# A change to a kernel

A Trainium2 kernel in raw Bass. Each change is traced through the code before it is run; then its result is given, and at the end why.

## The inputs

From the reference program:

~~~python
kernel_name = 'mk_vit_tower_d1_tok_img4096_r4_6351e1'
~~~

The reference program's inputs, by name, type and shape:

~~~text
x: float32 [32, 128, 64, 2]
L0_tok_log_dt: float32 [128]
L0_tok_B: float32 [128, 64, 2]
L0_tok_inv_A_real: float32 [128, 64]
L0_tok_A_imag: float32 [128, 64]
L0_attn_weight: float32 [1024, 1024]
L0_attn_bias: float32 [1024]
L0_ffn_W: float32 [1024, 1024]
L0_ffn_b: float32 [1024]
L0_ffn_A: float32 [4, 8, 1024]
L0_ffn_Bm: float32 [4, 1024, 8]
L0_ffn_Wr: float32 [4, 1024]
~~~

## The kernel

This version passes the check below. Parts that the changes do not touch are left out, as marked.

~~~python
from contextlib import ExitStack
from math import factorial, log, pi
import concourse.bass as bass
from concourse import mybir
F32 = mybir.dt.float32
F32R = mybir.dt.float32r
F16 = mybir.dt.float16
BF16 = mybir.dt.bfloat16
U32 = mybir.dt.uint32
ALU = mybir.AluOpType
ACT = mybir.ActivationFunctionType
AX = mybir.AxisListType
P = 128
C, H, N = 32, 128, 64
L = 1024
E, R = 4, 8
ER = E * R
G = ER + E
KB = L // P
HT = 8
TT = HT * C
TILES = H // HT
SUB = TT // P
HS = P // C
KL = 3 * ER + 2
HALF = L // 2
# ... lines 27 to 36 left out
LN2_HI = 0.693359375
LN2_LO = LN2 - LN2_HI
EXPS = 14
# ... lines 40 to 46 stand in the diff
PRE = EXPS + 40
def at_least(engine, semaphore, value):
    if isinstance(value, int) and value <= 0:
        return
    engine.wait_ge(semaphore, value)
def program(nc, x, log_dt, B, inv_A_real, A_imag, attn_w, attn_b, ffn_w, ffn_b, lora_a, lora_b,
            gate_w, out):
    with ExitStack() as ctx:
        def sb(name, shape, dt=F32):
            return ctx.enter_context(nc.sbuf_tensor(name, shape, dt))
        def sem(name):
            return ctx.enter_context(nc.semaphore(name))
# ... lines 59 to 63 left out
        lb = sb("lb", [KL, L], F32R)
        ident = sb("ident", [P, P])
        steps_b = sb("steps_b", [P, P])
        steps_a = sb("steps_a", [P, NA])
        half_pi = sb("half_pi", [P, 1])
        quarter = sb("quarter", [P, 1])
        eps = sb("eps", [P, 1])
        ones = sb("ones", [P, 2])
        q1 = sb("q1", [P, KB, H])
        q2 = sb("q2", [P, KB, H])
        z_re = sb("z_re", [P, H])
# ... lines 75 to 81 stand in the diff
        unscale = sb("unscale", [P, 2])
        x_raw = sb("x_raw", [P, SUB, 2, 2 * N])
        x_t = sb("x_t", [P, 2, TT])
        phase = sb("phase", [P, HT, P])
        decay = sb("decay", [P, HT, P])
        turn_u = sb("turn_u", [P, 2, HT, P])
# ... lines 88 to 93 left out
        h2_tok = sb("h2_tok", [P, SUB, L])
        xn = sb("xn", [P, L])
        x2 = sb("x2", [P, SUB, L])
        result = sb("result", [P, SUB, L])
        junk = sb("junk", [P, L], BF16)
        stat_1 = sb("stat_1", [P, 8])
        stat_2 = sb("stat_2", [P, 8])
# ... lines 101 to 103 left out
        lora_split = sb("lora_split", [P, KL], F32R)
        lora_t = sb("lora_t", [KL, P], F32R)
        params = sb("params", [P, 1280])
        spare = sb("spare", [P, L])
        stage = sb("stage", [P, KB, L])
        wg_hi, wg_lo = wg[:, :, 0, :], wg[:, :, 1, :]
        proj = params[:, 1100:1100 + G]
        turn, u = turn_u[:, 0, :, :], turn_u[:, 1, :, :]
        x2_tok = stage[:, KB - 2, :]
        def by_token(buffer, part):
            return buffer.bitcast(F16).rearrange("p (s l) -> p s l", s=2)[:, part, :]
        def x1_part(part):
            return x1[:, :].bitcast(F16).rearrange("p (s k t) -> p s k t", s=2, k=KB)[:, part, :, :]
        def x2_part(i, part):
            return x2[:, i, :].bitcast(F16).rearrange("p (s k t) -> p s k t", s=2, k=KB)[:, part, :, :]
        ps_g1 = ctx.enter_context(nc.psum_tensor("ps_g1", [P, 2, HALF], F32))
        ps_g2 = ctx.enter_context(nc.psum_tensor("ps_g2", [P, 2, HALF], F32))
        ps_a = ctx.enter_context(nc.psum_tensor("ps_a", [P, 2, HALF], F32))
        ps_x = ctx.enter_context(nc.psum_tensor("ps_x", [P, HALF], F32))
        ps_p = ctx.enter_context(nc.psum_tensor("ps_p", [P, HALF], F32))
        def whole(ps):
            return ps[:, :, :].rearrange("p a b -> p (a b)")
# ... lines 126 to 133 left out
        s_pre_pe = sem("prologue_pe_done")
        s_q = sem("q_copied")
        s_wload = [sem(f"weight_block_loaded_{n}") for n in range(2 * KB)]
# ... lines 137 to 142 stand in the diff
        s_wt = sem("attn_weight_block_transposed")
        s_wf, s_wf_0 = sem("ffn_weight_transposed"), sem("first_ffn_rows_transposed")
        s_power = sem("weight_power_done")
        s_whi = sem("weight_hi_done")
        s_wlo = sem("weight_lo_done")
# ... lines 148 to 151 left out
        s_lbn = sem("lora_b_split")
        s_lbt = sem("lora_b_transposed")
        s_lb_sb = sem("lora_b_copied")
# ... lines 155 to 162 stand in the diff
        s_decay = sem("decay_ready")
        s_sin = sem("sines_ready")
        s_u = sem("u_ready")
# ... lines 166 to 171 left out
        s_ssq1, s_ssq2 = sem("square_sum1_ready"), sem("square_sum2_ready")
        s_log1, s_log2 = sem("log_var1_ready"), sem("log_var2_ready")
        s_y1, s_y2 = sem("rstd_guess1_ready"), sem("rstd_guess2_ready")
        s_nw1, s_nw2 = sem("newton1_done"), sem("newton2_done")
        s_xn1, s_xn2 = sem("normalised1_ready"), sem("normalised2_ready")
        s_hi1, s_hi2 = sem("x1_hi_ready"), sem("x2_hi_ready")
        s_lo1, s_lo2 = sem("x1_lo_ready"), sem("x2_lo_ready")
        s_x1, s_x2 = sem("x1_transposed"), sem("x2_transposed")
        s_g1 = sem("attn_product_done")
        s_h2 = sem("h2_ready")
# ... lines 182 to 195 left out
        attn_slots = [h2_tok[:, 0, :], h2_tok[:, 1, :], xn[:, :], x2[:, 0, :], x2[:, 1, :], result[:, 0, :],
                      result[:, 1, :], spare[:, :]]
        wg_rows, wg_norm_rows = spare[0:G, :], x1[0:G, :]
        def raw_block(n):
            return attn_slots[n] if n < KB else stage[:, n - KB, :]
# ... lines 201 to 207 stand in the diff
        def ffn_split(n, part):
            if n < KB + 2:
                return by_token((h2_tok, x2)[n - KB][:, 1, :], part)
            return by_token(stage[:, n - KB - 2, :], part)
        def ffn_columns(n, part):
            return (wf_hi, wf_lo)[part][:, :, (n - KB) * P:(n - KB + 1) * P]
        def split_done(n):
            return SPLITS.index(n) + 1
        area = {"y": y[:, :], "x1_tok": x1_tok[:, :], "params": params[:, :], "x1": x1[:, :],
                "m": m[:, :, :, :].rearrange("p a b c -> p (a b c)"),
# ... lines 218 to 252 left out
        lbn = params[:, KB * ER:KB * (ER + KL)].bitcast(F32R).rearrange("p (a b) -> p a b", b=KL)
# ... lines 254 to 262 left out
        def _(sp):
# ... lines 264 to 271 left out
            def turn_weights(first, end):
                for n in range(first, end):
                    for part, ready in enumerate((s_whi, s_wlo)):
                        sp.wait_ge(ready, split_done(n))
                        sp.dma_start_transpose(ffn_columns(n, part), ffn_split(n, part))\
                            .then_inc(s_wf_0 if n == KB else s_wf, 16)
            def turn_x1(t, i):
                at_least(sp, s_g1, 2 * t + i)
                sp.wait_ge(s_hi1, 2 * t + i + 1)
                sp.dma_start_transpose(x1_part(0), by_token(x1_tok[:, :], 0)).then_inc(s_x1, 16)
                sp.wait_ge(s_lo1, 2 * t + i + 1)
                sp.dma_start_transpose(x1_part(1), by_token(x1_tok[:, :], 1)).then_inc(s_x1, 16)
            def turn_x2(t, i):
                at_least(sp, s_g2, 2 * t + i - 1)
                sp.wait_ge(s_hi2, 2 * t + i + 1)
                sp.dma_start_transpose(x2_part(i, 0), by_token(x2_tok, 0)).then_inc(s_x2, 16)
                sp.wait_ge(s_lo2, 2 * t + i + 1)
                sp.dma_start_transpose(x2_part(i, 1), by_token(x2_tok, 1)).then_inc(s_x2, 16)
# ... lines 290 to 297 left out
            for n in range(KB):
                sp.dma_start(raw_block(n), attn_rows[n]).then_inc(s_wload[n], 16)
            load_x(0)
            sp.dma_start(bias_bc[:, :], attn_b.unsqueeze(0).broadcast_to((P, L))).then_inc(s_bias, 16)
            for n in range(KB, 2 * KB):
                sp.dma_start(raw_block(n), ffn_rows[n - KB]).then_inc(s_wload[n], 16)
# ... lines 304 to 308 left out
                             lora_b[:, j * P:(j + 1) * P, :].rearrange("e p r -> p e r")).then_inc(s_lb, 16)
            sp.dma_start(lbb, ffn_b.rearrange("(j p) -> p j", p=P),
                         allow_slow_non_contiguous=True).then_inc(s_lb, 16)
# ... lines 312 to 327 stand in the diff
                    if i == 0 and t + 2 < TILES:
                        load_x(t + 2)
                    if (t, i) != (TILES - 1, 1):
                        turn_x1(*after(t, i))
                    turn_x2(t, i)
            t = TILES - 1
            store(t, 0)
            for o in range(2):
                sp.wait_ge(s_result_last, o + 1)
                for q in range(HS if o == 0 else 2):
                    sp.dma_start(out_rows[HT * t + HS + q, :, o * HALF:(o + 1) * HALF],
                                 result[q * C:(q + 1) * C, 1, o * HALF:(o + 1) * HALF]).then_inc(s_out[1], 16)
            sp.wait_ge(s_out[0], 64 * TILES)
            sp.wait_ge(s_out[1], 64 * (TILES - 1) + 128)
        @block.tensor
        def _(pe):
            def turn_x(T):
                pe.wait_ge(s_x, 64 * T + 64)
                at_least(pe, s_xt_sb, T)
                for part in range(2):
                    for i in range(SUB):
                        rows = x_raw[:, i, :, :].rearrange("p d (n r) -> p r (d n)", r=2)[:, part, :]
                        mm = pe.transpose(ps_x[:, part * TT + i * P:part * TT + (i + 1) * P], rows,
                                          ident[:, :])
                mm.then_inc(s_xt, 1)
            def s4(T, i):
                if isinstance(T, int) and (T, i) == (0, 0):
                    pe.wait_ge(s_u_0, 1)
                else:
                    pe.wait_ge(s_u, T + 1)
                pe.wait_ge(s_m, 2 * T + i + 1)
                at_least(pe, s_xn1, 2 * T + i)
                for a in range(KB):
                    for q in range(HS):
# ... lines 362 to 372 stand in the diff
            def attn(t, i):
                pe.wait_ge(s_x1, 32 * (2 * t + i + 1))
                at_least(pe, s_h2, 2 * t + i)
                attn_part(t, i, range(KB)).then_inc(s_g1, 1)
            def add_squares(rows, ps_low, ps_high, first, last):
                for k in range(KB):
                    part = rows[:, k * P:(k + 1) * P]
                    mm = pe.matmul((ps_low, ps_high)[k // 4][:, k % 4 * P:(k % 4 + 1) * P], part, part,
                                   start=first and k % 4 == 0, stop=last and k % 4 == 3)
                return mm
            def square_attn(first, end):
                for n in range(first, end):
                    pe.wait_ge(s_wload[n], 16)
                    mm = add_squares(raw_block(n), ps_g2[:, 0, :], ps_g2[:, 1, :], n == 0, n == KB - 1)
                if end == KB:
                    mm.then_inc(s_norm, 1)
            def square_ffn(first, end):
                for n in range(first, end):
                    pe.wait_ge(s_wload[n], 16)
                    add_squares(raw_block(n), ps_x, ps_p, n == KB, False)
# ... lines 393 to 395 left out
            def turn_weight(n):
                for ps, ks in attn_pieces(n):
                    for k in range(ks.start, ks.stop):
                        mm = pe.transpose(ps[:, (k - ks.start) * P:(k - ks.start + 1) * P],
                                          raw_block(n)[:, k * P:(k + 1) * P], ident[:, :])
                mm.then_inc(s_wt, 1)
            def project(t, i):
# ... lines 403 to 405 left out
                for k in range(KB):
                    pe.matmul(ps_p[:, 0:2 * G], x2_hi[:, k, :], wg[:, k, :, :].rearrange("p a b -> p (a b)"),
                              start=k == 0, stop=False)
                    mm = pe.matmul(ps_p[:, 0:G], x2_lo[:, k, :], wg_hi[:, k, :], start=False, stop=k == KB - 1)
                mm.then_inc(s_proj, 1)
            def ffn_part(t, i, ks):
# ... lines 412 to 419 left out
            def turn_lora(t, i):
                pe.wait_ge(s_soft, 6 * (2 * t + i) + 6)
                pe.transpose(ps_p[0:KL, P:2 * P], lora_split[:, :].bitcast(F32), ident[:, :])\
                    .then_inc(s_lora_t, 1)
            def ffn_end(t, i):
                pe.wait_ge(s_lora_sb, 2 * t + i + 1)
                for o in range(2):
                    mm = pe.matmul(ps_g2[:, o, :], lora_t[:, :], lb[:, o * HALF:(o + 1) * HALF],
                                   start=False, stop=True)
                mm.then_inc(s_g2, 1)
            def turn_lora_a():
                pe.wait_ge(s_wg, 32)
                for k in range(KB):
                    mm = pe.transpose(ps_p[:, k * G:(k + 1) * G], wg_rows[:, k * P:(k + 1) * P], ident[0:G, 0:G])
# ... lines 434 to 442 stand in the diff
            pe.wait_ge(s_const, 3)
            pe.wait_ge(s_pre_dve, EXPS + 1)
            pe.transpose(ps_p[:, 0:P], zr.rearrange("p a b -> p (a b)"), ident[:, :]).then_inc(s_pre_pe, 1)
            pe.wait_ge(s_pre_dve, EXPS + 8)
            pe.transpose(ps_a[:, 0, 0:P], zt.rearrange("p a b -> p (a b)"), ident[:, :]).then_inc(s_pre_pe, 1)
            square_attn(2, KB)
            turn_x(0)
            pe.wait_ge(s_pre_act, 6)
            for first, dst, ready in ((0, ps_g1, PRE - 1), (N, ps_a, PRE)):
                pe.wait_ge(s_pre_dve, ready)
                for a in range(KB):
                    mm = pe.transpose(dst[:, a // 4, (a % 4) * P:(a % 4 + 1) * P], qn[:, a, first:first + 2 * N],
                                      ident[:, :])
                mm.then_inc(s_pre_pe, 1)
# ... lines 457 to 459 left out
            pe.wait_ge(s_pre_act, 3)
            square_ffn(KB, KB + 2)
            pe.wait_ge(s_diag, 1)
# ... lines 463 to 515 stand in the diff
            t = TILES - 1
            step(t, 0)
            attn(t, 1)
            project(t, 0)
            ffn_part(t, 0, range(0, 6))
            turn_lora(t, 0)
            ffn_part(t, 0, range(6, KB))
            ffn_end(t, 0)
            project(t, 1)
            pe.wait_ge(s_h2, 2 * TILES)
            for o in range(2):
# ... lines 527 to 533 left out
                pe.wait_ge(s_lora_sb, 2 * TILES)
                pe.matmul(ps_g1[:, o, :], lora_t[:, :], lb[:, cols], start=False, stop=True).then_inc(s_g2_last, 1)
        @block.scalar
        def _(act):
            def copy_x(T):
                act.wait_ge(s_xt, T + 1)
                at_least(act, s_terms, 4 * T)
# ... lines 541 to 566 stand in the diff
                act.preload_act_table_set("natural_log_exp_and_others")
            def square_1(T, i):
                act.wait_ge(s_nm1, 2 * T + i + 1)
                act.activation(junk[:, :], whole(ps_a), ACT.Square, bias=stat_1[:, 1:2],
                               accum_out=stat_1[:, 2:3]).then_inc(s_ssq1, 1)
            def square_2(t, i):
                act.wait_ge(s_nm2, 2 * t + i + 1)
                act.activation(junk[:, :], h2_tok[:, i, :], ACT.Square, bias=stat_2[:, 1:2],
                               accum_out=stat_2[:, 2:3]).then_inc(s_ssq2, 1)
            def rstd_guess(T, i, stat, ready, log, done):
                act.wait_ge(ready, 2 * T + i + 1)
                act.activation(stat[:, 3:4], stat[:, 2:3], ACT.Ln, bias=eps[:, :], scale=1 / L).then_inc(log, 1)
                act.wait_ge(log, 2 * T + i + 1)
                act.activation(stat[:, 4:5], stat[:, 3:4], ACT.Exp, scale=-0.5).then_inc(done, 1)
            def high_1(T, i):
                act.wait_ge(s_xn1, 2 * T + i + 1)
                at_least(act, s_x1, 32 * (2 * T + i))
                act.activation(by_token(x1_tok[:, :], 0), y[:, :], ACT.Copy).then_inc(s_hi1, 1)
            def high_2(t, i):
                act.wait_ge(s_xn2, 2 * t + i + 1)
                at_least(act, s_x2, 32 * (2 * t + i))
                act.activation(by_token(x2_tok, 0), xn[:, :], ACT.Copy).then_inc(s_hi2, 1)
            def gate_exp(t, i):
# ... lines 590 to 595 stand in the diff
                    act.wait_ge(s_wt, n + 1)
                    for ps, ks in attn_pieces(n):
                        a = act.activation(attn_columns(n, 0, ks), ps.rearrange("p (k o) -> p k o", o=P), ACT.Copy,
                                           scale=scale[:, 0:1])
                    a.then_inc(s_whi, 1)
            def ffn_hi(*blocks):
                for n in blocks:
                    act.wait_ge(s_power, 10)
                    if n < KB + 2:
                        act.wait_ge(s_wt, (2, 5)[n - KB])
                    else:
                        act.wait_ge(s_wlo, split_done(n - 2))
                    act.activation(ffn_split(n, 0), raw_block(n), ACT.Copy, scale=scale[:, 1:2]).then_inc(s_whi, 1)
            act.preload_act_table_set("exp_and_others")
            act.wait_ge(s_fill, 1)
            act.wait_ge(s_small, 64)
            act.wait_ge(s_pre_dve, EXPS + 1)
            act.activation(th, zr[:, 0, :], ACT.Tanh, scale=0.5).then_inc(s_pre_act, 1)
            act.activation(ex, zr[:, 0, :], ACT.Exp).then_inc(s_pre_act, 1)
            act.wait_ge(s_pre_pe, 1)
            act.activation(z_re[:, :], ps_p[:, 0:P], ACT.Copy).then_inc(s_pre_act, 1)
# ... lines 617 to 620 left out
            act.activation(wexp, wexp, ACT.Exp).then_inc(s_pre_act, 1)
# ... lines 622 to 625 left out
            act.activation(cs, ph_k, ACT.Sin, bias=half_pi[:, :], scale=-BELOW_TWO_PI).then_inc(s_pre_act, 1)
            act.wait_ge(s_pre_pe, 2)
            act.activation(z_turn[:, :], ps_a[:, 0, 0:P], ACT.Copy).then_inc(s_pre_act, 1)
# ... lines 629 to 635 left out
            act.activation(q1[:, :, :].rearrange("p a b -> p (a b)"), whole(ps_g1), ACT.Copy).then_inc(s_q, 1)
            act.wait_ge(s_pre_pe, 4)
            act.activation(q2[:, :, :].rearrange("p a b -> p (a b)"), whole(ps_a), ACT.Copy).then_inc(s_q, 1)
            sines(0)
            first_decays(1)
            act.wait_ge(s_bias_dve, 1)
            act.activation(bias_bc[:, :], bias_bc[:, :], ACT.Identity, bias=bias_stat[:, 1:2],
                           accum_out=bias_stat[:, 2:3]).then_inc(s_bias_act, 1)
# ... lines 644 to 691 stand in the diff
                square_2(t, i)
# ... lines 693 to 699 stand in the diff
            t = TILES - 1
            step(t, 0, False)
            square_2(t, 1)
            rstd_guess(t, 1, stat_2, s_ssq2, s_log2, s_y2)
            gate_exp(t, 0)
            high_2(t, 1)
            gate_exp(t, 1)
# ... lines 707 to 711 left out
        def _(pool):
# ... lines 713 to 715 left out
                               pattern=[[-1, P]], channel_multiplier=1).then_inc(s_const, 1)
            pool.iota(steps_a[:, 2:NA], pattern=[[P, KB]], base=0, channel_multiplier=0,
# ... lines 718 to 741 stand in the diff
            def link(op, *args, **kwargs):
                at_least(dve, s_pre_dve, done[0])
# ... lines 744 to 822 left out
            def round_turns(T):
                dve.wait_ge(s_quarter, T + 1)
                dve.tensor_scalar(turn[:, :, :], phase[:, :, :], MAGIC, MAGIC, ALU.add, ALU.subtract)\
                    .then_inc(s_round, 1)
                dve.wait_ge(s_round, T + 1)
                dve.tensor_tensor(turn[:, :, :], turn[:, :, :], phase[:, :, :], ALU.subtract).then_inc(s_frac, 1)
            def make_u(T):
                dve.wait_ge(s_sin, T + 1)
                dve.wait_ge(s_decay, T + 1)
                at_least(dve, s_s4, 2 * T)
                dve.tensor_tensor(u[:, :, :], decay[:, :, :], turn[:, :, :], ALU.mult).then_inc(s_u, 1)
            def make_first_u(half):
                heads = slice(HS * half, HS * half + HS)
                dve.wait_ge(s_sin, 1)
                dve.wait_ge((s_decay_0, s_decay)[half], 1)
                dve.tensor_tensor(u[:, heads, :], decay[:, heads, :], turn[:, heads, :], ALU.mult)\
                    .then_inc((s_u_0, s_u)[half], 1)
            def make_m(T, i):
# ... lines 841 to 845 left out
                for part, dst in enumerate((m[:, i, :, :], m_im[:, :, :])):
# ... lines 847 to 850 left out
                    if isinstance(T, int) and J == 0:
                        dve.wait_ge(s_q, part + 1)
# ... lines 853 to 856 left out
            def keep_h(T, i):
                J = 2 * T + i
                dve.wait_ge(s_s4, J + 1)
                dve.scalar_tensor_tensor(out=h_tok[:, i, :], in0=whole(ps_a), scalar=1.0, in1=bias_bc[:, :],
                                         op0=ALU.mult, op1=ALU.add, accum_out=stat_1[:, 0:1]).then_inc(s_htok, 1)
                dve.wait_ge(s_htok, J + 1)
                dve.tensor_scalar(stat_1[:, 1:2], stat_1[:, 0:1], -1 / L, bias_stat[:, 3:4], ALU.mult, ALU.add)\
                    .then_inc(s_nm1, 1)
# ... lines 865 to 876 left out
            def normalise_1(T, i):
                J = 2 * T + i
                newton(J, stat_1, s_y1, s_nw1)
                at_least(dve, s_lo1, J)
                dve.tensor_scalar(y[:, :], whole(ps_a), stat_1[:, 1:2], stat_1[:, 7:8],
                                  ALU.add, ALU.mult).then_inc(s_xn1, 1)
            def low_1(T, i):
                dve.wait_ge(s_hi1, 2 * T + i + 1)
# ... lines 885 to 895 stand in the diff
                dve.tensor_scalar(stat_2[:, 1:2], stat_2[:, 0:1], -1 / L, None, ALU.mult).then_inc(s_nm2, 1)
            def normalise_2(t, i):
                j = 2 * t + i
                newton(j, stat_2, s_y2, s_nw2)
                at_least(dve, s_lo2, j)
                dve.tensor_scalar(xn[:, :], h2_tok[:, i, :], stat_2[:, 1:2], stat_2[:, 7:8], ALU.add, ALU.mult)\
                    .then_inc(s_xn2, 1)
            def low_2(t, i):
                dve.wait_ge(s_hi2, 2 * t + i + 1)
                at_least(dve, s_x2, 32 * (2 * t + i))
                dve.tensor_tensor(by_token(x2_tok, 1), xn[:, :], by_token(x2_tok, 0), ALU.subtract)\
                    .then_inc(s_lo2, 1)
            def gate_begin(t, i):
# ... lines 909 to 914 left out
                dve.tensor_reduce(stat_g[:, 0:1], proj[:, ER:G], AX.X, ALU.max).then_inc(s_soft, 1)
# ... lines 916 to 918 left out
            def gate_end(t, i):
# ... lines 920 to 930 left out
                dve.tensor_copy(lora_split[:, 0:2 * ER].rearrange("p (a b) -> p a b", a=2),
                                lora[:, :].unsqueeze(1).broadcast_to((P, 2, ER))).then_inc(s_soft, 1)
# ... lines 933 to 935 left out
            def copy_lora(t, i):
                dve.wait_ge(s_lora_t, 2 * t + i + 1)
                at_least(dve, s_g2, 2 * t + i)
                dve.tensor_copy(lora_t[:, :], ps_p[0:KL, P:2 * P]).then_inc(s_lora_sb, 1)
            def finish(t, i):
                dve.wait_ge(s_g2, 2 * t + i + 1)
                at_least(dve, s_out[i], 64 * t)
                dve.scalar_tensor_tensor(out=result[:, i, :], in0=whole(ps_g2), scalar=unscale[:, 1:2],
                                         in1=h2_tok[:, i, :], op0=ALU.mult, op1=ALU.add).then_inc(s_result, 1)
            def weight_norms(k, pieces):
                dve.wait_ge(s_norm, k + 1)
# ... lines 947 to 959 stand in the diff
                dve.wait_ge(s_wall, k + 2)
                dve.tensor_scalar(pw, top[:, k, 1:2], 1e-30, None, ALU.max).then_inc(s_power, 1)
# ... lines 962 to 971 left out
            def attn_lo(*blocks):
                for n in blocks:
                    dve.wait_ge(s_whi, split_done(n))
                    for ps, ks in attn_pieces(n):
                        a = dve.scalar_tensor_tensor(out=attn_columns(n, 1, ks),
                                                     in0=ps.rearrange("p (k o) -> p k o", o=P), scalar=scale[:, 0:1],
                                                     in1=attn_columns(n, 0, ks), op0=ALU.mult, op1=ALU.subtract)
                    a.then_inc(s_wlo, 1)
            def ffn_lo(*blocks):
                for n in blocks:
                    dve.wait_ge(s_whi, split_done(n))
                    dve.scalar_tensor_tensor(out=ffn_split(n, 1), in0=raw_block(n), scalar=scale[:, 1:2],
                                             in1=ffn_split(n, 0), op0=ALU.mult, op1=ALU.subtract).then_inc(s_wlo, 1)
# ... lines 985 to 991 left out
            def split_lora_b():
# ... lines 993 to 998 left out
                dve.tensor_copy(lbn[:, :, KL - 2:KL - 1], lbb.unsqueeze(2)).then_inc(s_lbn, 1)
# ... lines 1000 to 1013 left out
            dve.wait_ge(s_bias_dve, 2)
            keep_h(0, 0)
# ... lines 1016 to 1065 stand in the diff
                keep_h(*n)
                if following:
                    make_m(t + 1, i)
                normalise_1(*n)
                if waves:
                    round_turns(t + 1)
                low_1(*n)
                if waves:
                    make_u(t + 1)
                keep_h2(t, i)
                gate_begin(*b)
                normalise_2(t, i)
# ... lines 1078 to 1084 stand in the diff
            step(t, 0, False, False)
            finish(t - 1, 1)
            keep_h2(t, 1)
            gate_begin(t, 0)
            normalise_2(t, 1)
            gate_end(t, 0)
# ... lines 1091 to 1100 left out
def kernel(**inputs):
# ... lines 1102 to 1112 left out
    result = run_bass_kernel_spmd(nc, [arrays], core_ids=[0])
    return result.results[0]["out"]
~~~

## The check

Each version is built for the chip and then run in the instruction-level simulator with its race detector on. The run must end, and the outputs must be finite and agree with the reference within bounds. A version can fail by a data race, a semaphore race, a deadlock, NaN or inf, wrong values, a read of memory that it has not written, or a refusal by the build. The simulator fills memory that was never written with NaN and refuses most reads of bytes that still belong to an earlier tile.

## Change 1, to the kernel above

~~~diff
--- before.py
+++ after.py
@@ -40,7 +40,7 @@
 NOT_SIGN = 0x7FFFFFFF
 EXPONENT = 0x7F800000
 ROOT = 2.0 ** 64
-SPLITS = (0, 1, 2, 3, 8, 4, 9, 5, 6, 10, 7, 11, 12, 13, 14, 15)
+SPLITS = (0, 1, 2, 3, 4, 5, 6, 7, 8, 9, 10, 11, 12, 13, 14, 15)
 BELOW_PI = 3.1415925
 BELOW_TWO_PI = 6.283185
 NA = KB + 2
@@ -75,7 +75,7 @@
         z_turn = sb("z_turn", [P, H])
         bias_bc = sb("bias_bc", [P, L])
         bias_stat = sb("bias_stat", [P, 4])
-        norms = sb("norms", [P, 4])
+        norms = sb("norms", [P, 8])
         top = sb("top", [P, 2, 2])
         power = sb("power", [P, 2])
         scale = sb("scale", [P, 2])
@@ -137,6 +137,7 @@
         s_wg = sem("lora_a_loaded")
         s_wgn = sem("lora_a_loaded_for_norm")
         s_norm = sem("weight_squares_summed")
+        s_rows = sem("weight_row_squares_summed")
         s_diag = sem("weight_norms_read")
         s_top = sem("weight_top_over_blocks")
         s_wall = sem("weight_top_over_partitions")
@@ -155,8 +156,6 @@
         s_x = sem("x_loaded")
         s_xt = sem("x_transposed")
         s_xt_sb = sem("x_transposed_copied")
-        s_phase = sem("phase_ready")
-        s_arg = sem("exponent_ready")
         s_quarter = sem("quarter_turn_added")
         s_round = sem("whole_turns_ready")
         s_frac = sem("turn_fractions_ready")
@@ -201,7 +200,7 @@
         def attn_columns(n, part, ks):
             return (wa_hi, wa_lo)[part][:, ks, n * P:(n + 1) * P]
         def attn_pieces(n):
-            ps = (ps_g1, ps_g2, ps_g1, ps_g2, ps_a, None, ps_g2, None)[n]
+            ps = (ps_g1, ps_g2, ps_g1, ps_g2, ps_g2, None, ps_g2, None)[n]
             if ps is None:
                 return [(ps_x[:, :], slice(0, 4)), (ps_p[:, :], slice(4, KB))]
             return [(whole(ps), slice(0, KB))]
@@ -312,16 +311,16 @@
             sp.wait_ge(s_norm, 2)
             turn_x1(0, 0)
             load_x(1)
-            turn_weights(KB, KB + 3)
+            turn_x1(0, 1)
+            turn_weights(KB, KB + 1)
             sp.wait_ge(s_wt, KB)
             load_lora_a(wg_rows, s_wg)
-            turn_weights(KB + 3, KB + 4)
-            turn_x1(0, 1)
-            turn_weights(KB + 4, 2 * KB)
+            turn_weights(KB + 1, KB + 5)
             turn_x2(0, 0)
+            turn_weights(KB + 5, 2 * KB)
             load_x(2)
+            turn_x2(0, 1)
             turn_x1(1, 0)
-            turn_x2(0, 1)
             for t in range(1, TILES):
                 for i in range(SUB):
                     store(t - 1, i)
@@ -362,11 +361,11 @@
                         mm = pe.matmul(ps_a[q * C:(q + 1) * C, a // 4, (a % 4) * P:(a % 4 + 1) * P],
                                        m[:, i, q, a * C:(a + 1) * C], u[:, HS * i + q, :], start=True, stop=True)
                 mm.then_inc(s_s4, 1)
-            def attn_part(t, i, ks, halves=(0, 1)):
+            def attn_part(t, i, ks, halves=(0, 1), ps=ps_g1):
                 for k in ks:
                     for part, ws in ((0, wa_hi), (0, wa_lo), (1, wa_hi)):
                         for o in halves:
-                            mm = pe.matmul(ps_g1[:, o, :], x1_part(part)[:, k, :], ws[:, k, o * HALF:(o + 1) * HALF],
+                            mm = pe.matmul(ps[:, o, :], x1_part(part)[:, k, :], ws[:, k, o * HALF:(o + 1) * HALF],
                                            start=k == 0 and part == 0 and ws is wa_hi,
                                            stop=k == KB - 1 and part == 1)
                 return mm
@@ -434,9 +433,10 @@
                 mm.then_inc(s_wg_t, 1)
             def turn_lora_b():
                 pe.wait_ge(s_lbn, 3)
+                pe.wait_ge(s_h2, 1)
                 for o in range(2):
                     for j in range(4):
-                        mm = pe.transpose(ps_g2[0:KL, o, j * P:(j + 1) * P], lbn[:, 4 * o + j, :].bitcast(F32),
+                        mm = pe.transpose(ps_g1[0:KL, o, j * P:(j + 1) * P], lbn[:, 4 * o + j, :].bitcast(F32),
                                           ident[:, :])
                     mm.then_inc(s_lbt, 1)
             square_attn(0, 2)
@@ -463,53 +463,59 @@
             turn_weight(1)
             pe.wait_ge(s_q, 2)
             s4(0, 0)
-            square_ffn(KB + 2, 2 * KB)
+            square_ffn(KB + 2, KB + 4)
             square_lora_a()
             pe.wait_ge(s_wlo, split_done(0))
             turn_weight(2)
             pe.wait_ge(s_wlo, split_done(1))
             turn_weight(3)
-            pe.wait_ge(s_xn1, 1)
+            pe.wait_ge(s_wlo, split_done(3))
             turn_weight(4)
             pe.wait_ge(s_diag, 2)
             turn_weight(5)
             pe.wait_ge(s_x1, 32)
-            pe.wait_ge(s_wlo, split_done(3))
             attn_part(0, 0, range(0, 1), (0,))
+            pe.wait_ge(s_wlo, split_done(4))
             turn_weight(6)
-            attn_part(0, 0, range(1, 5), (0,))
-            pe.wait_ge(s_wlo, split_done(4))
+            attn_part(0, 0, range(1, 2), (0,))
             s4(0, 1)
-            attn_part(0, 0, range(5, KB), (0,))
             pe.wait_ge(s_wlo, split_done(5))
             turn_weight(7)
+            attn_part(0, 0, range(2, KB), (0,))
             pe.wait_ge(s_wlo, split_done(7))
             attn_part(0, 0, range(KB), (1,)).then_inc(s_g1, 1)
             turn_x(1)
             turn_lora_a()
-            attn(0, 1)
+            pe.wait_ge(s_x1, 64)
+            attn_part(0, 1, range(KB), ps=ps_g2).then_inc(s_g1, 1)
             turn_lora_b()
-            s4(1, 0)
             pe.wait_ge(s_wg_hi, 1)
             pe.wait_ge(s_wg_lo, 1)
             project(0, 0)
             pe.wait_ge(s_lb_sb, 2)
             pe.wait_ge(s_wf_0, 32)
             pe.wait_ge(s_wf, 32 * (KB - 1))
-            ffn_part(0, 0, range(0, 6))
-            turn_lora(0, 0)
-            ffn_part(0, 0, range(6, KB))
-            ffn_end(0, 0)
+            pe.wait_ge(s_h2, 2)
+            def ffn(t, i):
+                ffn_part(t, i, range(0, 6))
+                turn_lora(t, i)
+                ffn_part(t, i, range(6, KB))
+                ffn_end(t, i)
             def step(t, i):
                 b = before(t, i)
                 s4(*after(t, i))
                 attn(t, i)
                 project(*b)
-                ffn_part(*b, range(0, 6))
-                turn_lora(*b)
-                ffn_part(*b, range(6, KB))
-                ffn_end(*b)
-            with pe.Fori(1, TILES - 1) as t:
+                ffn(*b)
+            ffn(0, 0)
+            s4(1, 0)
+            project(0, 1)
+            ffn(0, 1)
+            turn_x(2)
+            s4(1, 1)
+            attn(1, 0)
+            step(1, 1)
+            with pe.Fori(2, TILES - 1) as t:
                 turn_x(t + 1)
                 step(t, 0)
                 step(t, 1)
@@ -541,26 +547,21 @@
                 act.activation(x_t[:, :, :].rearrange("p a b -> p (a b)"), ps_x[:, :], ACT.Copy)\
                     .then_inc(s_xt_sb, 1)
             def phases(T):
+                at_least(act, s_frac, T)
                 for k in range(HT):
                     a = act.activation(phase[:, k, :], steps_b[:, :], ACT.Identity,
-                                       scale=z_turn[:, T * HT + k:T * HT + k + 1], bias=quarter[:, :])
+                                       scale=z_turn[:, bass.ds(T * HT + k, 1)], bias=quarter[:, :])
                 a.then_inc(s_quarter, 1)
             def first_decays(half):
                 for k in range(HS * half, HS * half + HS):
                     a = act.activation(decay[:, k, :], steps_b[:, :], ACT.Exp, scale=z_re[:, k:k + 1])
                 a.then_inc((s_decay_0, s_decay)[half], 1)
-            def second_decays():
-                act.wait_ge(s_u, 1)
+            def decays(T):
+                act.wait_ge(s_u, T)
                 for k in range(HT):
-                    a = act.activation(decay[:, k, :], steps_b[:, :], ACT.Exp, scale=z_re[:, HT + k:HT + k + 1])
+                    a = act.activation(decay[:, k, :], steps_b[:, :], ACT.Exp,
+                                       scale=z_re[:, bass.ds(T * HT + k, 1)])
                 a.then_inc(s_decay, 1)
-            def quarters(T):
-                act.wait_ge(s_phase, T - 1)
-                act.activation(phase[:, :, :], phase[:, :, :], ACT.Identity, bias=quarter[:, :])\
-                    .then_inc(s_quarter, 1)
-            def decays(T):
-                act.wait_ge(s_arg, T - 1)
-                act.activation(decay[:, :, :], decay[:, :, :], ACT.Exp).then_inc(s_decay, 1)
             def sines(T):
                 act.wait_ge(s_frac, T + 1)
                 act.activation(turn[:, :, :], turn[:, :, :], ACT.Sin, scale=-BELOW_TWO_PI).then_inc(s_sin, 1)
@@ -590,6 +591,12 @@
                 act.wait_ge(s_soft, 6 * (2 * t + i) + 2)
                 act.activation(gates[:, :], proj[:, ER:G], ACT.Exp, scale=unscale[:, 1:2], bias=stat_g[:, 1:2],
                                accum_out=stat_g[:, 2:3]).then_inc(s_gexp, 1)
+            def square_rows(*blocks):
+                for n in blocks:
+                    act.wait_ge(s_wload[n], 16)
+                    at_least(act, s_rows, n - KB - KB // 2)
+                    act.activation(junk[:, :], raw_block(n), ACT.Square,
+                                   accum_out=norms[:, n - KB:n - KB + 1]).then_inc(s_rows, 1)
             def attn_hi(*blocks):
                 for n in blocks:
                     act.wait_ge(s_power, 5)
@@ -644,48 +651,48 @@
             attn_hi(0, 1)
             square_1(0, 0)
             rstd_guess(0, 0, stat_1, s_ssq1, s_log1, s_y1)
+            square_rows(12, 13)
             high_1(0, 0)
             attn_hi(2, 3)
-            ffn_hi(8)
-            attn_hi(4)
-            ffn_hi(9)
-            attn_hi(5, 6)
-            act.wait_ge(s_frac, 1)
-            phases(1)
+            square_rows(14, 15)
+            attn_hi(4, 5)
+            act.wait_ge(s_rows, KB // 2)
             square_1(0, 1)
             rstd_guess(0, 1, stat_1, s_ssq1, s_log1, s_y1)
-            ffn_hi(10)
-            attn_hi(7)
+            attn_hi(6, 7)
             high_1(0, 1)
-            ffn_hi(11, 12)
+            ffn_hi(8, 9, 10)
             copy_x(1)
-            second_decays()
             square_2(0, 0)
             rstd_guess(0, 0, stat_2, s_ssq2, s_log2, s_y2)
-            ffn_hi(13, 14, 15)
+            ffn_hi(11, 12)
             act.wait_ge(s_wlo, split_done(14))
             high_2(0, 0)
-            sines(1)
+            ffn_hi(13, 14, 15)
             act.wait_ge(s_wg_t, 1)
             act.activation(wg_hi, ps_p[:, 0:KB * G].rearrange("p (k o) -> p k o", o=G), ACT.Copy,
                            scale=scale[:, 1:2]).then_inc(s_wg_hi, 1)
+            phases(1)
+            square_2(0, 1)
+            rstd_guess(0, 1, stat_2, s_ssq2, s_log2, s_y2)
             for o in range(2):
                 act.wait_ge(s_lbt, o + 1)
-                act.activation(lb[:, o * HALF:(o + 1) * HALF], ps_g2[0:KL, o, :], ACT.Copy).then_inc(s_lb_sb, 1)
+                act.activation(lb[:, o * HALF:(o + 1) * HALF], ps_g1[0:KL, o, :], ACT.Copy).then_inc(s_lb_sb, 1)
+            high_2(0, 1)
+            gate_exp(0, 0)
+            decays(1)
+            sines(1)
             square_1(1, 0)
             rstd_guess(1, 0, stat_1, s_ssq1, s_log1, s_y1)
+            gate_exp(0, 1)
             high_1(1, 0)
-            gate_exp(0, 0)
-            square_2(0, 1)
-            rstd_guess(0, 1, stat_2, s_ssq2, s_log2, s_y2)
-            high_2(0, 1)
+            phases(2)
+            decays(2)
+            copy_x(2)
             def step(t, i, waves):
                 n = after(t, i)
                 square_1(*n)
                 rstd_guess(*n, stat_1, s_ssq1, s_log1, s_y1)
-                if waves:
-                    quarters(t + 1)
-                    decays(t + 1)
                 high_1(*n)
                 if waves:
                     sines(t + 1)
@@ -693,7 +700,17 @@
                 rstd_guess(t, i, stat_2, s_ssq2, s_log2, s_y2)
                 gate_exp(*before(t, i))
                 high_2(t, i)
-            with act.Fori(1, TILES - 1) as t:
+            square_1(1, 1)
+            rstd_guess(1, 1, stat_1, s_ssq1, s_log1, s_y1)
+            high_1(1, 1)
+            sines(2)
+            square_2(1, 0)
+            rstd_guess(1, 0, stat_2, s_ssq2, s_log2, s_y2)
+            high_2(1, 0)
+            step(1, 1, False)
+            with act.Fori(2, TILES - 1) as t:
+                phases(t + 1)
+                decays(t + 1)
                 copy_x(t + 1)
                 step(t, 0, True)
                 step(t, 1, False)
@@ -718,24 +735,12 @@
                       allow_small_or_imprecise_dtypes=True).then_inc(s_const, 1)
             pool.iota(steps_b[:, :], pattern=[[1, P]], base=0, channel_multiplier=0,
                       allow_small_or_imprecise_dtypes=True).then_inc(s_const, 1)
-            def wave(dst, z, T):
-                return pool.tensor_tensor(dst[:, :, :],
-                                          z[:, bass.ds(T * HT, HT)].unsqueeze(2).broadcast_to((P, HT, P)),
-                                          steps_b[:, :].unsqueeze(1).broadcast_to((P, HT, P)), ALU.mult)
-            def waves(T):
-                pool.wait_ge(s_frac, T)
-                wave(phase, z_turn, T).then_inc(s_phase, 1)
-                pool.wait_ge(s_u, T)
-                wave(decay, z_re, T).then_inc(s_arg, 1)
             def top_over_partitions(k):
                 pool.wait_ge(s_top, k + 1)
                 pool.partition_all_reduce(top[:, k, 1:2], top[:, k, 0:1], P, bass.bass_isa.ReduceOp.max)\
                     .then_inc(s_wall, 1)
             top_over_partitions(0)
             top_over_partitions(1)
-            waves(2)
-            with pool.Fori(1, TILES - 2) as t:
-                waves(t + 2)
         @block.vector
         def _(dve):
             done = [0]
@@ -885,11 +890,11 @@
                 at_least(dve, s_x1, 32 * (2 * T + i))
                 dve.tensor_tensor(by_token(x1_tok[:, :], 1), y[:, :], by_token(x1_tok[:, :], 0), ALU.subtract)\
                     .then_inc(s_lo1, 1)
-            def keep_h2(t, i):
+            def keep_h2(t, i, ps=ps_g1):
                 j = 2 * t + i
                 dve.wait_ge(s_g1, j + 1)
                 at_least(dve, s_result, j - 1)
-                dve.scalar_tensor_tensor(out=h2_tok[:, i, :], in0=whole(ps_g1), scalar=unscale[:, 0:1],
+                dve.scalar_tensor_tensor(out=h2_tok[:, i, :], in0=whole(ps), scalar=unscale[:, 0:1],
                                          in1=h_tok[:, i, :], op0=ALU.mult, op1=ALU.add,
                                          accum_out=stat_2[:, 0:1]).then_inc(s_h2, 1)
                 dve.wait_ge(s_h2, j + 1)
@@ -947,13 +952,16 @@
                 for j, ps in enumerate(pieces):
                     cols = slice(j * ps.shape[1], (j + 1) * ps.shape[1])
                     blocks = ps.shape[1] // P
+                    norm = 2 * k + j
                     a = dve.scalar_tensor_tensor(out=y[:, cols].rearrange("p (k o) -> p k o", o=P),
                                                  in0=ps.rearrange("p (k o) -> p k o", o=P), scalar=1.0,
                                                  in1=ident[:, :].unsqueeze(1).broadcast_to((P, blocks, P)),
-                                                 op0=ALU.mult, op1=ALU.mult, accum_out=norms[:, 2 * k + j:2 * k + j + 1])
+                                                 op0=ALU.mult, op1=ALU.mult, accum_out=norms[:, norm:norm + 1])
                 a.then_inc(s_diag, 1)
                 dve.wait_ge(s_diag, k + 1)
-                dve.tensor_reduce(top[:, k, 0:1], norms[:, 2 * k:2 * k + len(pieces)], AX.X, ALU.max)\
+                if k:
+                    dve.wait_ge(s_rows, KB // 2)
+                dve.tensor_reduce(top[:, k, 0:1], norms[:, (0, 2)[k]:(1, KB)[k]], AX.X, ALU.max)\
                     .then_inc(s_top, 1)
             def split_scales(k):
                 pw, sc, un = power[:, k:k + 1], scale[:, k:k + 1], unscale[:, k:k + 1]
@@ -1016,50 +1024,50 @@
             attn_lo(0, 1)
             normalise_1(0, 0)
             low_1(0, 0)
+            attn_lo(2, 3)
             dve.wait_ge(s_lo1, 1)
             weight_norms(1, [ps_x[:, :], ps_p[:, :]])
-            attn_lo(2, 3)
+            make_first_u(1)
             split_scales(1)
-            ffn_lo(8)
-            make_first_u(1)
             make_m(0, 1)
-            attn_lo(4)
-            ffn_lo(9)
-            attn_lo(5)
+            attn_lo(4, 5)
             keep_h(0, 1)
             attn_lo(6)
-            ffn_lo(10)
+            normalise_1(0, 1)
             attn_lo(7)
-            normalise_1(0, 1)
-            ffn_lo(11)
             low_1(0, 1)
-            round_turns(1)
-            ffn_lo(12)
-            dve.wait_ge(s_wf_0, 32)
+            ffn_lo(8, 9, 10)
             keep_h2(0, 0)
             split_lora_b()
             dve.tensor_scalar(lora_split[:, KL - 2:KL], ones[:, 0:2], scale[:, 1:2], XSCALE, ALU.mult, ALU.mult)\
                 .then_inc(s_lbn, 1)
-            ffn_lo(13, 14)
+            ffn_lo(11)
             normalise_2(0, 0)
-            ffn_lo(15)
+            ffn_lo(12)
             low_2(0, 0)
-            make_m(1, 0)
-            make_u(1)
+            ffn_lo(13, 14, 15)
             dve.wait_ge(s_wg_hi, 1)
             dve.scalar_tensor_tensor(out=wg_lo, in0=ps_p[:, 0:KB * G].rearrange("p (k o) -> p k o", o=G),
                                      scalar=scale[:, 1:2], in1=wg_hi, op0=ALU.mult, op1=ALU.subtract)\
                 .then_inc(s_wg_lo, 1)
+            dve.wait_ge(s_wf_0, 32)
+            keep_h2(0, 1, ps_g2)
+            round_turns(1)
+            normalise_2(0, 1)
+            gate_begin(0, 0)
+            low_2(0, 1)
+            gate_end(0, 0)
+            make_m(1, 0)
+            copy_lora(0, 0)
+            make_u(1)
             make_m(1, 1)
+            finish(0, 0)
             keep_h(1, 0)
+            gate_begin(0, 1)
             normalise_1(1, 0)
+            gate_end(0, 1)
             low_1(1, 0)
-            gate_begin(0, 0)
-            keep_h2(0, 1)
-            gate_end(0, 0)
-            normalise_2(0, 1)
-            low_2(0, 1)
-            copy_lora(0, 0)
+            copy_lora(0, 1)
             def step(t, i, following, waves):
                 n, b = after(t, i), before(t, i)
                 finish(t - 1, i)
@@ -1078,7 +1086,27 @@
                 gate_end(*b)
                 low_2(t, i)
                 copy_lora(*b)
-            with dve.Fori(1, TILES - 1) as t:
+            finish(0, 1)
+            keep_h(1, 1)
+            make_m(2, 0)
+            normalise_1(1, 1)
+            round_turns(2)
+            low_1(1, 1)
+            make_u(2)
+            keep_h2(1, 0)
+            normalise_2(1, 0)
+            low_2(1, 0)
+            keep_h(2, 0)
+            make_m(2, 1)
+            normalise_1(2, 0)
+            low_1(2, 0)
+            keep_h2(1, 1)
+            gate_begin(1, 0)
+            normalise_2(1, 1)
+            gate_end(1, 0)
+            low_2(1, 1)
+            copy_lora(1, 0)
+            with dve.Fori(2, TILES - 1) as t:
                 step(t, 0, True, True)
                 step(t, 1, True, False)
             t = TILES - 1
~~~

### Trace

1. Diff inventory.
- `SPLITS` becomes the identity order, so `split_done(n)` is n+1 for n = 0..15.
- `norms` grows from 4 to 8 columns. `s_rows` is new; `s_phase` and `s_arg` go.
- `attn_pieces(4)` moves from `ps_a` to `ps_g2`.
- SP: `turn_x1(0, 1)` moves ahead of the ffn weight transposes; `turn_x2(0, 0)` and `turn_x2(0, 1)` are re-placed.
- PE: `attn_part` gains `ps`; `turn_lora_b` writes `ps_g1` after `s_h2` 1; the prologue is reordered and tile 1 is peeled; the loop starts at 2.
- ACT: `phases`/`decays` replace the Pool waves with dynamic slices; `square_rows` is new; the prologue is reordered and tile 1 peeled.
- Pool: the waves and their loop go.
- DVE: `keep_h2` gains `ps`; `weight_norms` writes and reads new columns of `norms`; the prologue is reordered and tile 1 peeled.

2. The split counters first. Do the increments of `s_whi` and `s_wlo` follow the new `SPLITS`? ACT issues `attn_hi(0, 1)`, `(2, 3)`, `(4, 5)`, `(6, 7)`, then `ffn_hi(8, 9, 10)`, `(11, 12)`, `(13, 14, 15)`. DVE issues `attn_lo(0, 1)`, `(2, 3)`, `(4, 5)`, `6`, `7`, then `ffn_lo(8, 9, 10)`, `(11)`, `(12)`, `(13, 14, 15)`. Both are ascending, so value n+1 does name block n on both semaphores.

3. `attn_pieces(4)` in `ps_g2`. Block 3 used the same bank pair. `pe.wait_ge(s_wlo, split_done(3))` is 4, which comes after the DVE has read block 3 out; its `s_whi` was waited by the DVE before that. `turn_weight(6)`, also in `ps_g2`, waits `split_done(4)` = 5. The banks are handed on in order.

4. `attn_part(0, 0, range(0, 1), (0,))` writes `ps_g1[:, 0, :]` and reads weight columns 0..511, blocks 0..3. The wait at 4 covers both block 2 leaving `ps_g1` and those columns. Half 1 needs blocks 4..7 and follows `split_done(7)` = 8. That closes.

5. `square_rows`. Blocks 12..15 land in `norms[:, 4]` to `norms[:, 7]`; `weight_norms(1, ...)` writes columns 2 and 3. The reduce reads `norms[:, 2:8]` after `dve.wait_ge(s_rows, KB // 2)`, which is 4, so every column has a writer. `junk` is rewritten only after `at_least(act, s_rows, n - KB - KB // 2)`, and `square_1(0, 1)` follows `act.wait_ge(s_rows, KB // 2)`. Does the ACT reach these without needing the second scale? They precede `ffn_hi`, and `attn_hi(2, 3)` needs only `s_power` 5 and `s_wt` 4, which PE gives after `s_wlo` 2, from `attn_lo(0, 1)` ahead of DVE's `s_rows` wait, so no cycle forms here.

6. The ffn split slots. `ffn_hi(8)` writes `h2_tok[:, 1, :]`, raw attn block 1, after `s_wt` 2. `ffn_hi(9)` writes `x2[:, 1, :]`, raw block 4, after `s_wt` 5. `ffn_hi(10)` writes `stage[:, 0, :]`, raw block 8, after `s_wlo` 9. DVE `ffn_lo(8)` needs only `s_whi` 9, already issued by the ACT, so `ffn_hi(10)` proceeds. `ffn_hi(11)` needs `s_wlo` 10 and `ffn_hi(12)` needs 11, both produced by `ffn_lo(8, 9, 10)`.

7. Next on ACT, after `ffn_hi(11, 12)`:
`act.wait_ge(s_wlo, split_done(14))`
`high_2(0, 0)`
`ffn_hi(13, 14, 15)`.
The wait protects `x2_tok = stage[:, KB - 2, :]`, that is `stage[:, 6, :]`, which is `raw_block(14)`. Its value is `SPLITS.index(14) + 1` = 15. Can `s_wlo` reach 15 at this place? The printed increments are in `attn_lo` and `ffn_lo`, one per block, 16 in all. After blocks 0..12 the count is 13. The 15th comes from `ffn_lo(14)`, which begins with `dve.wait_ge(s_whi, split_done(14))`, again 15. The ACT has then issued `ffn_hi` only through block 12, so `s_whi` is 13. Blocks 13 and 14 of `s_whi` stand behind the very wait in question, on the same engine stream. The removed line of the old order had `ffn_hi(13, 14, 15)` before the wait; the new one puts it after.

8. Can the DVE supply it by another route? Its order is `ffn_lo(11)`, `normalise_2(0, 0)`, `ffn_lo(12)`, `low_2(0, 0)`, `ffn_lo(13, 14, 15)`. `low_2` opens with `dve.wait_ge(s_hi2, 2 * t + i + 1)`, which is 1, incremented by `high_2(0, 0)` alone. So the DVE stops even before `ffn_lo(13)`, with `s_wlo` at 13, while the ACT wants 15. Even past `low_2`, `ffn_lo(13)` would want `s_whi` 14, with 13 available. Each engine waits for the other, independent of timing. The overview page of the Trainium skill says that each engine has its own instruction stream and program counter and synchronizes only through semaphores, so nothing skips the ACT past its wait.

9. Do the engines get that far, or does something else stop them first? SP `turn_x1(0, 1)` wants `s_g1` 1 and `s_hi1` 2. PE gives `s_g1` 1 after `s_wlo` 8, and ACT `high_1(0, 1)` runs after `attn_hi(6, 7)`; DVE `normalise_1(0, 1)` precedes it. `copy_x(1)` wants `s_xt` 2 from `turn_x(1)`, which follows `s_g1` on PE. `square_2(0, 0)` wants `s_nm2` 1 from `keep_h2(0, 0)`, which needs `s_g1` 1. All are available, so the ACT arrives at the wait.

10. Any race before that point? `keep_h2(0, 0)` reads `ps_g1`; `turn_lora_b` writes `ps_g1` only after `pe.wait_ge(s_h2, 1)`. `attn_part(0, 1, ..., ps=ps_g2)` follows `s_wlo` 8, which covers block 6 leaving `ps_g2`. `weight_norms(1, ...)` overwrites `y` after `dve.wait_ge(s_lo1, 1)`, and `low_1(0, 0)` had itself waited `s_hi1` 1, so both readers are done.

11. Remaining places, briefly. The Pool waits on `s_frac` and `s_u` leave together with `s_phase` and `s_arg` and their ACT waits, so no printed line uses the deleted names. `keep_h2(0, 1, ps_g2)` overwrites `h2_tok[:, 1, :]` after `s_wf_0` 32, the transposes of block 8. The peeled tile 1 is never reached. Lines of `split_lora_b` and `newton` are left out and do not bear on the cycle.

12. Weighing. One fault is certain on every schedule: ACT at `s_wlo` ≥ 15 with `ffn_hi(13, 14, 15)` behind it, DVE at `s_hi2` ≥ 1. The earlier accesses traced are ordered. The forecast is that the run will stop with ACT and DVE waiting on each other for ever, and PE and SP then blocked behind them.

Verdict before the run: it deadlocks (chance of passing: 3 in 100).

### Result

The version deadlocked.

~~~text
DeadlockException: Deadlock detected!
simulate(): machine quiescent with 10 timeline(s) still parked — deadlock:
  Core 0: ACT waits for DVE, DVE waits for ACT.
  The program has branches, so an instruction said to be still to come may never run.
  Core 0: ACT is stuck at I-2380 (EventSemaphore, just before kernel.py:589): weight_lo_done (Sem138) is 13 and must be >= 15. DVE I-2993 (TensorScalarPtr, kernel.py:991) would add 1, but comes 1 instruction after I-2991, where DVE is stuck; 2 more instructions would add to it.
  Core 0: DVE is stuck at I-2991 (TensorTensor, kernel.py:911): x2_hi_ready (Sem174) is 0 and must be >= 1. ACT I-2381 (Activation, kernel.py:589) would add 1, but comes 1 instruction after I-2380, where ACT is stuck; 7 more instructions would add to it.
  Core 0: PE is stuck at I-1101 (EventSemaphore, just before kernel.py:406): lora_a_hi_done (Sem140) is 0 and must be >= 1. ACT I-2392 (Activation, kernel.py:673) would add 1, but comes 8 instructions after I-2380, where ACT is stuck.
  Core 0: SP is stuck at I-129 (DmaTransposeAnt, kernel.py:286): x2_hi_ready (Sem174) is 0 and must be >= 1. ACT I-2381 (Activation, kernel.py:589) w
~~~

## Trying a fix

Steps 7 and 8 found it: ACT I-2380 needs `weight_lo_done` 15 but has 13, and DVE I-2991 needs `x2_hi_ready` 1 but has 0. A repair must put the splits of blocks 13 and 14 ahead of `high_2(0, 0)` on ACT and `low_2(0, 0)` on DVE.

~~~diff
--- before.py
+++ after.py
@@ -667,7 +667,7 @@
             rstd_guess(0, 0, stat_2, s_ssq2, s_log2, s_y2)
             ffn_hi(11, 12)
+            ffn_hi(13, 14, 15)
             act.wait_ge(s_wlo, split_done(14))
             high_2(0, 0)
-            ffn_hi(13, 14, 15)
             act.wait_ge(s_wg_t, 1)
             act.activation(wg_hi, ps_p[:, 0:KB * G].rearrange("p (k o) -> p k o", o=G), ACT.Copy,
@@ -1045,6 +1045,6 @@
             normalise_2(0, 0)
             ffn_lo(12)
+            ffn_lo(13, 14, 15)
             low_2(0, 0)
-            ffn_lo(13, 14, 15)
             dve.wait_ge(s_wg_hi, 1)
             dve.scalar_tensor_tensor(out=wg_lo, in0=ps_p[:, 0:KB * G].rearrange("p (k o) -> p k o", o=G),
~~~

`ffn_hi(13)` needs `s_wlo` 12 and `ffn_hi(14)` needs 13, both available; `ffn_lo(13, 14, 15)` then brings the 14 for `ffn_hi(15)` and the 15 for the wait. `x2_tok` is still written only after raw block 14 is read. SP reaches `turn_x2(0, 0)` with both halves coming. The risk is a second fault in the peeled tile 1 or the loops, which never ran; their printed waits appear to close. Chance of passing: 82 in 100.

The patched version passed the check.

The run confirms that the two moves clear the hang and that the peeled tile and loops end with correct values; it was not run on a chip. The patch cures the fault. It gives up only the change's placing of `high_2(0, 0)` and `low_2(0, 0)` ahead of the splits of blocks 13 to 15, which could not run. Of these, block 15 need not precede either. "A repair must put the splits" holds only while `x2_tok` stays in raw block 14's slot.

## Why change 1 failed

The deciding rule comes from the code: a wait can pass only if the increments that it still lacks can be issued without anything behind it. Here they stand behind the waits on both engines. In the passing kernel `ffn_hi(13, 14, 15)` stood before the ACT wait, and `ffn_lo(13, 14)` and `ffn_lo(15)` before `low_2(0, 0)`. The hang page of the Trainium skill lists unsatisfiable semaphore waits as a cause of hangs, so a chip would hang as well (not run).

The trace in hindsight. The forecast was right. Step 7 decided it with the count, and step 8 closed the cycle through `s_hi2`. Step 1 is wrong in one detail: `weight_norms` does not write new columns of `norms`, since `norm = 2 * k + j` names the same columns as before; only the columns that its reduce reads change. Step 9 said that ACT reaches the wait while leaving out the `s_terms` wait in `copy_x(1)`, whose increments are not among the printed lines; the result settles it, since ACT stopped past it. Step 11 set `split_lora_b` and `newton` aside although lines of them are left out; the result bears it out, since DVE got past them. Step 12's forecast that PE and SP stay blocked is confirmed by the first message.

To carry over. When a change reorders work on an engine, recount each wait that the move affects: total the increments that can be issued without anything behind it, and check that the producer of any missing one does not depend, directly or through another engine, on something behind that wait.
